# A change to a kernel

A Trainium2 kernel in raw Bass. Each change is traced through the code before it is run; then its result is given, and at the end why.

## The inputs

From the reference program:

~~~python
kernel_name = 'mk_gnn_preln_d4_gnn_r8_c592e9'
~~~

The reference program's inputs, by name, type and shape:

~~~text
x: float32 [2500, 256]
src: int32 [80000]
dst: int32 [80000]
edge_attr_256: float32 [80000, 256]
edge_type_8: int32 [80000]
L0_gnn_W_l: float32 [256, 256]
L0_gnn_W_r: float32 [256, 256]
L0_gnn_b_r: float32 [256]
L1_gnn_W1: float32 [256, 512]
L1_gnn_b1: float32 [512]
L1_gnn_bn_gamma: float32 [512]
L1_gnn_bn_beta: float32 [512]
L1_gnn_W2: float32 [512, 256]
L1_gnn_b2: float32 [256]
L1_gnn_ln_w: float32 [256]
L1_gnn_ln_b: float32 [256]
L1_gnn_gn_w: float32 [256]
L1_gnn_gn_b: float32 [256]
L1_gnn_gn_ms: float32 [256]
L2_gnn_weight: float32 [8, 256, 256]
L2_gnn_bias: float32 [256]
L3_gnn_W: float32 [256, 256]
L3_gnn_a_src: float32 [8, 32]
L3_gnn_a_dst: float32 [8, 32]
L3_gnn_gamma: float32 [256]
L3_gnn_beta: float32 [256]
~~~

## The kernel

This version passes the check below. Parts that the changes do not touch are left out, as marked.

~~~python
from contextlib import ExitStack
import concourse.bass as bass
from concourse import mybir
F32 = mybir.dt.float32
I32 = mybir.dt.int32
F16 = mybir.dt.float16
ALU = mybir.AluOpType
ACT = mybir.ActivationFunctionType
AX = mybir.AxisListType
def gnn_kernel(nc, a, out):
    N, D = a["x"].shape
    E = a["src"].shape[0]
    NW, WN = 20, 125
    GT, TE = 5, 128
    GE = GT * TE
    NG = E // GE
    RING = 5
    assert NW * WN == N and NG * GE == E and NG % RING == 0 and NG <= 128
    R = a["L2_gnn_weight"].shape[0]
    H, HD = a["L3_gnn_a_src"].shape
    DH = D + H
    D1 = a["L1_gnn_W1"].shape[1]
    KD, KH = D // 128, D1 // 128
    NC, CN = 5, N // 5
    EPS = 1e-5
    BIG = 1e30
    SLOPE = 0.2
    WEIGHT_LOADS = 20
    MM_STEPS = {0: 1, 2: R // 2, 3: 1}
    with ExitStack() as ctx:
        def sb(name, shape, dt=F32):
            return ctx.enter_context(nc.sbuf_tensor(name, shape, dt))
        def sem(name):
            return ctx.enter_context(nc.semaphore(name))
        h_table = [nc.dram_tensor(f"h_table{l}", (N, D), F32, kind="Internal").ap() for l in range(2)]
        xt_table = nc.dram_tensor("xt_table", (R * N, D), F32, kind="Internal").ap()
        start_table = nc.dram_tensor("start_table", (NG, GE), F32, kind="Internal").ap()
        hh_table = nc.dram_tensor("hh_table", (N, DH), F32, kind="Internal").ap()
        x = sb("x", [WN, NW, D])
        h = sb("h", [WN, NW, D])
        acc = sb("acc", [WN, NW, DH])
        stats = sb("stats", [WN, NW, 6])
        mean_var = sb("mean_var", [WN, NW, 2])
        rstd = sb("rstd", [WN, NW])
        shift = sb("shift", [WN, NW])
        stage = sb("stage", [128, RING * GT * (DH + D)])
        rows = stage[:, 0:RING * GT * DH].rearrange("p (r j c) -> p r j c", r=RING, j=GT)
        attr = stage[:, RING * GT * DH:].rearrange("p (r j c) -> p r j c", r=RING, j=GT)
        src_idx = sb("src_idx", [128, NG + RING, GT], I32)
        rel_idx = sb("rel_idx", [128, NG + RING, GT], I32)
        dst_f = sb("dst_f", [128, NG, GT])
        slot = sb("slot", [128, RING, GT], I32)
        spans = sb("spans", [1, 2, NG], I32)
        src_f = sb("src_f", [128, NG, GT])
        node_iota = sb("node_iota", [128, N])
        ident = sb("ident", [128, 128])
        ones = sb("ones", [128, 128])
        hT = sb("hT", [128, KD, N])
        scratch = hT[:].rearrange("p k n -> p (k n)")
        onehot_t = scratch[0:WN, 0:GE]
        penalty = scratch[0:WN, GE:2 * GE]
        msg = scratch[:, 2 * GE:2 * GE + GT * DH].rearrange("p (j c) -> p j c", j=GT)
        run = scratch[0:H, 2 * GE + GT * DH:3 * GE + GT * DH]
        tail = stage[:, RING * GT * DH:]
        diag = tail[:, 0:H * TE].rearrange("p (h e) -> p h e", h=H)
        masked = tail[0:WN, H * TE:2 * H * TE].rearrange("p (h e) -> p h e", h=H)
        starts = tail[0:H, 2 * H * TE:2 * H * TE + RING * GE].rearrange("p (r e) -> p r e", r=RING)
        last_f = sb("last_f", [128, NG, GT])
        last_max = sb("last_max", [128, GT, H + 1])
        seen = sb("seen", [WN, 1])
        tile_max = sb("tile_max", [WN, GT, H])
        node_ref = sb("node_ref", [WN, 2 * H])
        score = sb("score", [128, GT, H])
        s_dst = sb("s_dst", [WN, NW, H])
        run_max = sb("run_max", [WN, NW, H])
        decay = sb("decay", [WN, H])
        weight = sb("weight", [128, GT, H])
        z1T = stage[:, 0:KH * N].rearrange("p (k n) -> p k n", k=KH)
        nodes_b = sb("nodes_b", [WN, 2, 2 * D])
        nodesT_b = sb("nodesT_b", [128, 2, 4 * WN])
        onehot = [sb("onehot", [128, GT, WN])[:],
                  nodesT_b[:].rearrange("p b n -> p (b n)")[:, 0:GT * WN].rearrange("p (j n) -> p j n", j=GT)]
        xt_out = hT[0:WN, :, 0:R * D]
        hh_out = sb("hh_out", [WN, 2, DH])
        prod = sb("prod", [WN, 2, D])
        w0 = sb("w0", [128, 2 * KD, D])
        w1 = sb("w1", [128, KD, D1])
        w2 = sb("w2", [128, KH, D])
        w_rel = stage[:, RING * GT * (DH + D) - KD * R * D:].rearrange("p (k r d) -> p k r d", k=KD, r=R)
        w_att = sb("w_att", [128, KD, D])
        bias0 = sb("bias0", [WN, D])
        bias_rel = sb("bias_rel", [WN, D])
        gamma = sb("gamma", [WN, D])
        beta = sb("beta", [WN, D])
        a_src = sb("a_src", [WN, D])
        a_dst = sb("a_dst", [WN, D])
        v1 = sb("v1", [128, 3, KH])
        v2 = sb("v2", [128, 6, KD])
        st1 = sb("st1", [128, KH, NC, 6])
        mv1 = sb("mv1", [128, KH, 2])
        sc1 = sb("sc1", [128, 2, KH])
        st2 = sb("st2", [128, KD, NC, 6])
        mv2 = sb("mv2", [128, KD, 2])
        t2 = sb("t2", [128, 8, KD])
        g1 = sb("g1", [128, 4])
        psum = ctx.enter_context(nc.psum_tensor("psum", [128, 8 * 512], F32))
        bank = [psum[:, 512 * i:512 * i + 512] for i in range(8)]
        raw = stage[0:NG, 0:3 * GE].bitcast(I32).rearrange("p (a e) -> p a e", a=3)
        flt = stage[0:NG, 3 * GE:7 * GE].rearrange("p (a e) -> p a e", a=4)
        starts_g = stage[0:NG, 7 * GE:8 * GE]
        span_f = sb("span_f", [NG, 6])
        bounds = sb("bounds", [128, NW + RING + 1])
        cmp = sb("cmp", [NG, 2, NW - 1])
        rank = sb("rank", [NG, 7])
        src_g, rel_g, pos_g, win_g, above, inside, order = (scratch[0:NG, GE * k:GE * k + GE] for k in range(7))
        spare = stage[0:NG, 0:GE]
        iotas = scratch[:, 7 * GE:7 * GE + (NG * GT + 1 + TE) // 2].bitcast(F16)
        tile_iota, lane_iota = iotas[:, 0:NG * GT], iotas[:, NG * GT + 1:NG * GT + 1 + TE]
        zeros = sb("zeros", [128, 320])
        place_of_group = sb("place_of_group", [NG, 2])
        before = sb("before", [128, 128])
        reach = sb("reach", [NG, NW + 1])
        share = sb("share", [NG, NW])
        total = sb("total", [128, NW])
        offset = sb("offset", [128, NW])
        base = sb("base", [NG, NW + RING])
        moves = sb("moves", [128, 4, NG, GT])
        turn_t = scratch[:, 0:GT * 320].bitcast(F16).rearrange("p (j t) -> p j t", j=GT)
        turn_p = scratch[:, GT * 320:GT * 320 + GT * TE].bitcast(F16).rearrange("p (j k e) -> p j k e", j=GT, k=2)
        s_edges, s_x, s_w, s_const = sem("edges_loaded"), sem("x_loaded"), sem("weights_loaded"), sem("constants_ready")
        s_flt, s_lists_t, s_lists = sem("lists_float"), sem("lists_transposed"), sem("lists_ready")
        s_var = [sem(f"var_ready{l}") for l in range(5)]
        s_std = [sem(f"std_ready{l}") for l in range(5)]
        s_rstd = [sem(f"rstd_ready{l}") for l in range(5)]
        s_h = [sem(f"h_ready{l}") for l in range(4)]
        s_table = [sem(f"table_written{l}") for l in range(2)]
        s_x_new = {l: sem(f"x_new{l}") for l in (2, 3)}
        s_xt = [sem(f"xt_written{b}") for b in range(2)]
        s_hh = [sem(f"hh_written{b}") for b in range(2)]
        s_zero = [sem(f"acc_zero{l}") for l in range(4)]
        s_slot = [sem(f"slot_ready{l}") for l in range(4)]
        s_rows = [[sem(f"rows_gathered{l}_{b}") for b in range(RING)] for l in range(4)]
        s_attr = [sem(f"attr_loaded{b}") for b in range(RING)]
        s_onehot = [sem(f"onehot_ready{l}") for l in range(4)]
        s_sum = [sem(f"group_summed{l}") for l in range(4)]
        s_add, s_relu = sem("rows_added"), sem("rows_relu")
        s_nb, s_nt, s_ntc, s_mm, s_ev = ([sem(f"{n}{l}") for l in range(4)] for n in
                                         ("nodes_staged", "nodes_transposed", "nodesT_ready", "product_ready", "product_taken"))
        s_oht, s_ohtc, s_diag, s_spread, s_ref, s_back, s_arg, s_exp, s_msg, s_dec, s_dexp = (
            sem(n) for n in ("onehot_turned", "onehot_t_ready", "diag_ready", "scores_spread", "node_ref_ready",
                             "refs_at_edges", "exponent_ready", "exp_ready", "msg_ready", "decay_ready", "decay_exp"))
        s_z1p, s_z1, s_st1, s_sd1, s_bn, s_z1n = (sem(n) for n in ("z1_product", "z1_ready", "z1_stats", "z1_std", "bn_ready", "z1_normed"))
        s_z2p, s_z2, s_g = sem("z2_product"), sem("z2_ready"), sem("graph_sums_wanted")
        s_gp, s_sd, s_fin, s_ob, s_obt = sem("graph_sums"), sem("std_wanted"), sem("affine_ready"), sem("out_staged"), sem("out_transposed")
        s_sdr = sem("std_done")
        s_wrel = sem("w_rel_loaded")
        s_pen, s_pent, s_starts = sem("starts_ready"), sem("start_table_written"), [sem(f"starts_loaded{b}") for b in range(RING)]
        s_share, s_prefix, s_digits, s_digits_t, s_moves = (sem(n) for n in ("shares_ready", "shares_summed", "digits_ready", "digits_turned", "moves_ready"))
        s_turn, s_turned, s_perm, s_posi = sem("turns_ready"), sem("edges_turned"), sem("permuted_out"), sem("positions_ready")
# ... lines 160 to 163 left out
        def row_bc(v, n):
            return v.rearrange("(a d) -> a d", a=1).broadcast_to([n, v.shape[0]])
        def pairs(eng, step):
            for b in range(2):
                step(0, b, True)
            with eng.Fori(1, NW // 2) as i:
                for b in range(2):
                    step(i, b, False)
        def rings(eng, step):
            with eng.Fori(0, NG // RING) as i:
                for b in range(RING):
                    step(i, b)
        def each_window(eng, g, first_visit, further_visit, by=0):
            word = eng.value_load(spans[0:1, by, bass.ds(g, 1)], min_val=0, max_val=1024 + 32 * NW + NW - 1)
            why = "the list holds windows of nodes"
            first = nc.s_assert_within(eng.snap(word & 31), 0, NW - 1, skip_runtime_bounds_check_because=why)
            end = nc.s_assert_within(eng.snap((word >> 5) & 31), 1, NW, skip_runtime_bounds_check_because=why)
            mixed = eng.snap(word >> 10) if by == 0 else None
            first_visit(first, mixed)
            with eng.If(eng.snap(end - first) > 1):
                second = nc.s_assert_within(eng.snap(first + 1), 1, NW - 1, skip_runtime_bounds_check_because=why)
                with eng.Fori(second, end) as w:
                    further_visit(w, mixed)
        def ring_before(b):
            return (b - 1) % RING
        class Visits:
            def __init__(self, eng, steps=1):
                self.most = steps * NG * NW + 1
                self.eng, self.reg = eng, eng.alloc_register(f"visits_{nc.next_id()}")
                eng.reg_mov(self.reg, 0)
            def next(self):
                self.eng.reg_add(self.reg, self.reg, 1)
                return self.now()
            def now(self):
                return self.eng.snap(self.reg, min_val=1, max_val=self.most)
        def window(t, w):
            return t[:, bass.ds(w, 1), :].rearrange("p w d -> p (w d)")
        block = ctx.enter_context(nc.Block())
        @block.sync
        def _(sp):
# ... lines 204 to 228 left out
            sp.dma_start(h_table[1].rearrange("(w p) d -> p w d", p=WN), h[:]).then_inc(s_table[1], 16)
            attr_h = a["edge_attr_256"].rearrange("(g j p) d -> g p j d", j=GT, p=TE)
            for b in range(RING):
                sp.dma_start(attr[:, b, :, :], attr_h[b, :, :, :]).then_inc(s_attr[b], 16)
            with sp.Fori(0, NG // RING - 1) as i:
                for b in range(RING):
                    sp.wait_ge(s_add, RING * i + b + 1)
                    sp.dma_start(attr[:, b, :, :],
                                 attr_h[bass.ds(RING * i + RING + b, 1), :, :, :].rearrange("g p j d -> (g p) j d")
                                 ).then_inc(s_attr[b], 16)
            sp.wait_ge(s_z2p, KD * NC)
            for k in range(KD):
                sp.dma_start(w_rel[:, k, :, :], a["L2_gnn_weight"][:, 128 * k:128 * k + 128, :].rearrange("r p d -> p r d")
                             ).then_inc(s_wrel, 16)
            xt_h = xt_table.rearrange("(r w p) d -> w p r d", r=R, p=WN)
            def store_xt(i, b, first):
                sp.wait_ge(s_ev[2], R // 2 * (2 * i + b + 1))
                sp.dma_start(xt_h[bass.ds(2 * i + b, 1), :, :, :].rearrange("w p r d -> (w p) r d"),
                             xt_out[:, b, :].rearrange("p (r d) -> p r d", r=R)).then_inc(s_xt[b], 16)
            pairs(sp, store_xt)
            hh_h = hh_table.rearrange("(w p) d -> w p d", p=WN)
            def store_hh(i, b, first):
                sp.wait_ge(s_ev[3], 2 * i + b + 1)
                sp.dma_start(hh_h[bass.ds(2 * i + b, 1), :, :].rearrange("w p d -> (w p) d"),
                             hh_out[:, b, :]).then_inc(s_hh[b], 16)
            pairs(sp, store_hh)
            def load_starts(g, b):
                sp.dma_start(starts[:, b, :], start_table[bass.ds(g, 1), :].broadcast_to([H, GE])).then_inc(s_starts[b], 16)
            sp.wait_ge(s_x_new[2], 1)
            for b in range(RING):
                load_starts(b, b)
            with sp.Fori(0, NG // RING - 1) as i:
                for b in range(RING):
                    sp.wait_ge(s_slot[3], RING * i + b + RING + 1)
                    load_starts(RING * i + b + RING, b)
            sp.wait_ge(s_x_new[3], 1)
            sp.dma_start(out.rearrange("(w p) d -> p w d", p=WN), x[:]).then_inc(s_out, 16)
            sp.wait_ge(s_out, 16)
        @block.gpsimd
        def _(pool):
            nc.gpsimd.memset(ident[:], 0.0)
            nc.gpsimd.memset(ones[:], 1.0)
            nc.gpsimd.memset(src_idx[:, NG:, :], 0)
            nc.gpsimd.memset(rel_idx[:, NG:, :], 0)
            nc.gpsimd.memset(zeros[:], 0.0)
            nc.gpsimd.iota(place_of_group[:], [[GE - 1, 2]], base=0, channel_multiplier=GE, allow_small_or_imprecise_dtypes=True)
            nc.gpsimd.memset(before[:], 1.0)
            nc.gpsimd.memset(base[:], 0.0)
            nc.gpsimd.iota(tile_iota, [[1, NG * GT]], base=0, channel_multiplier=0, allow_small_or_imprecise_dtypes=True)
            nc.gpsimd.iota(lane_iota, [[1, TE]], base=0, channel_multiplier=0, allow_small_or_imprecise_dtypes=True)
            nc.gpsimd.iota(bounds[:], [[WN, NW + RING + 1]], base=0, channel_multiplier=0, allow_small_or_imprecise_dtypes=True)
            nc.gpsimd.iota(node_iota[:], [[1, N]], base=0, channel_multiplier=0, allow_small_or_imprecise_dtypes=True)
            pool.drain()
            nc.gpsimd.affine_select(out=before[:], in_=before[:], compare_op=ALU.is_gt, fill=0.0, base=0,
                                    pattern=[[1, 128]], channel_multiplier=-1)
            nc.gpsimd.affine_select(out=ident[:], in_=ident[:], compare_op=ALU.not_equal, fill=1.0, base=0,
                                    pattern=[[-1, 128]], channel_multiplier=1).then_inc(s_const, 1)
            nc.gpsimd.memset(acc[:], 0.0).then_inc(s_zero[0], 1)
            pool.wait_ge(s_lists, 1)
            pool.wait_ge(s_pent, 16)
            nc.gpsimd.memset(rows[:, :, :, D:D + 1], 1.0).then_inc(s_zero[0], 1)
            def gathers(l, table, width, written):
                for s, n in written:
                    pool.wait_ge(s, n)
                def step(i, b):
                    pool.wait_ge(s_slot[l], RING * i + b + 1)
                    pool.sem_inc(s_begun, 1)
                    for j in range(GT):
                        pool.indirect_dma_start(rows[:, b, j, 0:width], None, table,
                                                bass.IndirectOffsetOnAxis(ap=slot[:, b, j:j + 1], axis=0)
                                                ).then_inc(s_rows[l][b], 16)
                rings(pool, step)
            gathers(0, h_table[0], D, [(s_table[0], 16)])
            pool.wait_ge(s_nb[0], NW)
            nc.gpsimd.memset(acc[:], 0.0).then_inc(s_zero[1], 1)
            gathers(1, h_table[1], D, [(s_table[1], 16)])
            pool.wait_ge(s_perm, 1)
            nc.gpsimd.iota(moves[:, 2, :, :].rearrange("p g j -> p (g j)"), [[TE, NG * GT]], base=0, channel_multiplier=1,
                           allow_small_or_imprecise_dtypes=True).then_inc(s_posi, 1)
            pool.wait_ge(s_nb[1], NW)
            nc.gpsimd.memset(acc[:], 0.0).then_inc(s_zero[2], 1)
            gathers(2, xt_table, D, [(s_xt[b], 16 * NW // 2) for b in range(2)])
            pool.wait_ge(s_x_new[2], 1)
            nc.gpsimd.memset(acc[:], 0.0).then_inc(s_zero[3], 1)
            gathers(3, hh_table, DH, [(s_hh[b], 16 * NW // 2) for b in range(2)])
        @block.scalar
        def _(act):
            def normed(l):
                act.wait_ge(s_var[l], 1)
                nc.scalar.activation(rstd[:], rstd[:], ACT.Sqrt).then_inc(s_std[l], 1)
                act.wait_ge(s_rstd[l], 1)
                with act.Fori(0, NW) as w:
                    nc.scalar.activation(window(h, w), window(x, w), ACT.Relu,
                                         bias=shift[:, bass.ds(w, 1)], scale=rstd[:, bass.ds(w, 1)]).then_inc(s_h[l], 1)
            def turned(l, blocks):
                def step(i, b, first):
                    act.wait_ge(s_nt[l], 2 * i + b + 1)
                    if not first:
                        act.wait_ge(s_mm[l], MM_STEPS[l] * (2 * i + b - 1))
                    nc.scalar.activation(nodesT_b[:, b, 0:blocks * WN], bank[b][:, 0:blocks * WN], ACT.Copy
                                         ).then_inc(s_ntc[l], 1)
                pairs(act, step)
            normed(0)
            turned(0, 2 * KD)
            normed(1)
            def relu_rows(i, b):
                act.wait_ge(s_add, RING * i + b + 1)
                nc.scalar.activation(rows[:, b, :, 0:D], rows[:, b, :, 0:D], ACT.Relu).then_inc(s_relu, 1)
            rings(act, relu_rows)
            def keep_hT(i, b, first):
                act.wait_ge(s_nt[1], 2 * i + b + 1)
                nc.scalar.activation(hT[:, :, bass.ds(WN * (2 * i + b), WN)],
                                     bank[b][:, 0:KD * WN].rearrange("p (k n) -> p k n", k=KD), ACT.Copy
                                     ).then_inc(s_ntc[1], 1)
# ... lines 343 to 364 left out
            def final_relu(i, b, first):
                if not first:
                    act.wait_ge(s_obt, 2 * i + b - 1)
                for k in range(KD):
                    last = nc.scalar.activation(nodesT_b[:, b, WN * k:WN * k + WN], hT[:, k, bass.ds(WN * (2 * i + b), WN)],
                                                ACT.Relu, bias=t2[:, 7, k:k + 1], scale=t2[:, 6, k:k + 1])
                last.then_inc(s_ob, 1)
# ... lines 372 to 376 left out
            def attention(w, mixed):
                v = visits.next()
                act.wait_ge(s_oht, v)
                nc.scalar.activation(onehot_t[:, 0:4 * TE], bank[0][0:WN, :], ACT.Copy)
                nc.scalar.activation(onehot_t[:, 4 * TE:], bank[1][0:WN, 0:TE], ACT.Copy).then_inc(s_ohtc, 1)
                act.wait_ge(s_dec, v)
                nc.scalar.activation(decay[:], decay[:], ACT.Exp).then_inc(s_dexp, 1)
                act.wait_ge(s_arg, v)
                nc.scalar.activation(weight[:], score[:], ACT.Exp).then_inc(s_exp, 1)
# ... lines 386 to 392 left out
        def _(pe):
            pe.wait_ge(s_const, 1)
            pe.wait_ge(s_flt, 1)
            for i, part in enumerate((flt[:, 0, :], flt[:, 1, :], flt[:, 3, :])):
# ... lines 397 to 403 left out
            pe.wait_ge(s_share, 1)
            nc.tensor.matmul(bank[5][0:NG, 0:NW], before[0:NG, 0:NG], share[:], start=True, stop=True)
            nc.tensor.matmul(bank[5][:, NW:2 * NW], ones[0:NG, :], share[:], start=True, stop=True).then_inc(s_prefix, 1)
            def turn(l, blocks):
                def step(i, b, first):
                    pe.wait_ge(s_nb[l], 2 * i + b + 1)
                    if not first:
                        pe.wait_ge(s_ntc[l], 2 * i + b - 1)
                    for k in range(blocks):
                        last = nc.tensor.transpose(bank[b][:, WN * k:WN * k + WN], nodes_b[:, b, 128 * k:128 * k + 128],
                                                   ident[0:WN, 0:WN])
                    last.then_inc(s_nt[l], 1)
                return step
            def two_steps(first_step, second_step):
                for b in range(2):
                    first_step(0, b, True)
                for b in range(2):
                    second_step(0, b, True)
                with pe.Fori(1, NW // 2) as i:
                    for b in range(2):
                        first_step(i, b, False)
                    for b in range(2):
                        second_step(i, b, False)
            def sums(l, width, ready, after=lambda i, b: None):
                visits = Visits(pe)
                nc.tensor.matmul(bank[6][0:WN, 0:width], ident[:, 0:WN], zeros[:, 0:width], start=True, stop=True).then_inc(s_sum[l], 1)
                def step(i, b):
                    def visit(w, mixed):
                        pe.wait_ge(s_onehot[l], visits.next())
                        for j in range(GT):
                            last = nc.tensor.matmul(bank[6 + b % 2][0:WN, 0:width], onehot[b % 2][:, j, :], rows[:, b, j, 0:width],
                                                    start=(j == 0), stop=(j == GT - 1))
                        last.then_inc(s_sum[l], 1)
                    ready(i, b)
                    each_window(pe, RING * i + b, visit, visit, by=int(l == 2))
                    after(i, b)
# ... lines 440 to 451 left out
            def products0(i, b, first):
                pe.wait_ge(s_ntc[0], 2 * i + b + 1)
                if not first:
                    pe.wait_ge(s_ev[0], 2 * i + b - 1)
                for k in range(2 * KD):
                    last = nc.tensor.matmul(bank[2 + b][0:WN, 0:D], nodesT_b[:, b, WN * k:WN * k + WN], w0[:, k, :],
                                            start=(k == 0), stop=(k == 2 * KD - 1))
                last.then_inc(s_mm[0], 1)
            two_steps(turn(0, 2 * KD), products0)
            HALF = (NG * GT + 1) // 2
            def permute(j_stat, j_mov, start, stop):
                for k in range(2):
                    for part in range(2):
                        n = min(HALF, NG * GT - HALF * part)
                        last = nc.tensor.matmul(bank[2 * k + part][:, 0:n], j_stat(k), j_mov(HALF * part, n), start=start, stop=stop)
                return last
            pe.wait_ge(s_ntc[0], NW)
            pe.wait_ge(s_ev[0], NW)
            permute(lambda k: ident[:], lambda o, n: zeros[:, 0:n], True, False).then_inc(s_turned, 1)
            def permute_group(i, b):
                pe.wait_ge(s_turn, RING * i + b + 1)
                for j in range(GT):
                    last = permute(lambda k: turn_p[:, j, k, :], lambda o, n: turn_t[:, j, o:o + n], False, False)
                last.then_inc(s_turned, 1)
            sums(1, D, lambda i, b: pe.wait_ge(s_relu, RING * i + b + 1), permute_group)
            permute(lambda k: ident[:], lambda o, n: zeros[:, 0:n], False, True).then_inc(s_turned, 1)
            pe.wait_ge(s_perm, 1)
            pairs(pe, turn(1, KD))
            pe.wait_ge(s_ntc[1], NW)
            def z1_chunk(c, first):
                for m in range(KH):
                    if not first:
                        pe.wait_ge(s_z1, KH * (c - 1) + m + 1)
                    for k in range(KD):
                        last = nc.tensor.matmul(bank[2 + m][:, 0:CN], w1[:, k, 128 * m:128 * m + 128],
                                                hT[:, k, bass.ds(CN * c, CN)], start=(k == 0), stop=(k == KD - 1))
                    last.then_inc(s_z1p, 1)
            z1_chunk(0, True)
            with pe.Fori(1, NC) as c:
                z1_chunk(c, False)
            pe.wait_ge(s_z1n, KH)
            def z2_chunk(c, first):
                for m in range(KD):
                    if not first:
                        pe.wait_ge(s_z2, KD * (c - 1) + m + 1)
                    for k in range(KH):
                        last = nc.tensor.matmul(bank[m][:, 0:CN], w2[:, k, 128 * m:128 * m + 128],
                                                z1T[:, k, bass.ds(CN * c, CN)], start=(k == 0), stop=(k == KH - 1))
                    last.then_inc(s_z2p, 1)
            z2_chunk(0, True)
            with pe.Fori(1, NC) as c:
                z2_chunk(c, False)
            for n in range(2):
                pe.wait_ge(s_g, n + 1)
                nc.tensor.matmul(bank[4][:, 0:1], ones[:], g1[:, n:n + 1], start=True, stop=True).then_inc(s_gp, 1)
            def out_back(i, b, first):
                pe.wait_ge(s_ob, 2 * i + b + 1)
                if not first:
                    pe.wait_ge(s_ev[1], 2 * i + b - 1)
                for k in range(KD):
                    last = nc.tensor.transpose(bank[2 + b][0:WN, 128 * k:128 * k + 128],
                                               nodesT_b[:, b, WN * k:WN * k + WN], ident[:])
                last.then_inc(s_obt, 1)
            pairs(pe, out_back)
            def products2(i, b, first):
                pe.wait_ge(s_ntc[2], 2 * i + b + 1)
                for q in range(R // 2):
                    if not (first and b == 0):
                        pe.wait_ge(s_ev[2], R // 2 * (2 * i + b - 1) + q + 1)
                    for k in range(KD):
                        last = nc.tensor.matmul(bank[2 + q][0:WN, :], nodesT_b[:, b, WN * k:WN * k + WN],
                                                w_rel[:, k, 2 * q:2 * q + 2, :].rearrange("p r d -> p (r d)"),
                                                start=(k == 0), stop=(k == KD - 1))
                    last.then_inc(s_mm[2], 1)
# ... lines 526 to 531 left out
            def products3(i, b, first):
                pe.wait_ge(s_ntc[3], 2 * i + b + 1)
                if not first:
                    pe.wait_ge(s_ev[3], 2 * i + b - 1)
                for k in range(KD):
                    last = nc.tensor.matmul(bank[2 + b][0:WN, 0:D], nodesT_b[:, b, WN * k:WN * k + WN], w_att[:, k, :],
                                            start=(k == 0), stop=(k == KD - 1))
                last.then_inc(s_mm[3], 1)
            two_steps(turn(3, KD), products3)
            visits, tiles, fast = Visits(pe), Visits(pe, GT), Visits(pe)
            def weighted_sum(b):
                for j in range(GT):
                    last = nc.tensor.matmul(bank[6 + b % 2][0:WN, 0:DH], onehot[b % 2][:, j, :], msg[:, j, :], start=(j == 0),
                                            stop=(j == GT - 1))
                last.then_inc(s_sum[3], 1)
            def turn_scores(b):
                for j in range(GT):
                    last = nc.tensor.transpose(psum[0:H, 1024 + TE * j:1024 + TE * j + TE], rows[:, b, j, D:DH], ident[:])
                last.then_inc(s_sT, 1)
            def turn_onehots(b):
                for j in range(GT):
                    last = nc.tensor.transpose(bank[j // 4][0:WN, TE * (j % 4):TE * (j % 4) + TE], onehot[b % 2][:, j, :], ident[:])
                last.then_inc(s_oht, 1)
            def highest_by_scan(b):
                u = fast.next()
                pe.wait_ge(s_run, u)
                pe.sem_inc(s_scanned, 1)
                for j in range(GT):
                    last = nc.tensor.transpose(bank[5][:, H * j:H * j + H], run[:, TE * j:TE * j + TE], ident[0:H, 0:H])
                last.then_inc(s_runT, 1)
                pe.wait_ge(s_lastv, u)
                for j in range(GT):
                    last = nc.tensor.matmul(bank[5][0:WN, 64:64 + H + 1], onehot[b % 2][:, j, :], last_max[:, j, :], start=(j == 0), stop=(j == GT - 1))
                last.then_inc(s_nmax, 1)
            def highest_by_mask(b):
                for j in range(GT):
                    pe.wait_ge(s_diag, tiles.next())
                    for q in range(2):
                        last = nc.tensor.matmul(bank[2 + q][0:WN, :], onehot[b % 2][:, j, :],
                                                diag[:, 4 * q:4 * q + 4, :].rearrange("p h e -> p (h e)"), start=True, stop=True)
                    last.then_inc(s_spread, 1)
            nc.tensor.matmul(bank[6][0:WN, 0:DH], ident[:, 0:WN], zeros[:, 0:DH], start=True, stop=True).then_inc(s_sum[3], 1)
            def attention(b, before, apart):
                def visit(w, mixed):
                    v = visits.next()
                    if not apart:
                        pe.wait_ge(s_msg, v)
                        weighted_sum(before)
                    turn_scores(b)
                    pe.wait_ge(s_onehot[3], v)
                    turn_onehots(b)
                    def sum_before():
                        if apart:
                            pe.wait_ge(s_msg, v)
                            weighted_sum(before)
                    with pe.If(mixed > 0):
                        sum_before()
                        highest_by_mask(b)
                    with pe.Else():
                        highest_by_scan(b)
                        sum_before()
                    pe.wait_ge(s_ohtc, v)
                    pe.wait_ge(s_ref, v)
                    for j in range(GT):
                        last = nc.tensor.matmul(bank[4][:, 2 * H * j:2 * H * j + 2 * H], onehot_t[:, TE * j:TE * j + TE],
                                                node_ref[:], start=True, stop=True)
                    last.then_inc(s_back, 1)
                return visit
            def step3(i, b):
                pe.wait_ge(s_rows[3][b], 16 * GT * (i + 1))
                before = ring_before(b)
                each_window(pe, RING * i + b, attention(b, before, before % 2 != b % 2), attention(b, b, False))
            rings(pe, step3)
            pe.wait_ge(s_msg, visits.next())
            weighted_sum(RING - 1)
        @block.vector
        def _(dve):
            V = nc.vector
            dve.wait_ge(s_edges, 48)
            V.tensor_copy(flt[:, 0:3, :], raw[:])
            dve.drain()
            V.tensor_tensor(flt[:, 3, 0:GE - 1], flt[:, 0, 0:GE - 1], flt[:, 0, 1:GE], ALU.not_equal)
            V.memset(flt[:, 3, GE - 1:GE], 1.0).then_inc(s_flt, 1)
            V.scalar_tensor_tensor(rel_g, flt[:, 2, :], float(N), flt[:, 0, :], ALU.mult, ALU.add)
            V.tensor_copy(src_g, flt[:, 1, :])
            dve.drain()
            V.tensor_tensor(flt[:, 2, 0:GE - 1], flt[:, 0, 0:GE - 1], flt[:, 0, 1:GE], ALU.is_gt)
            V.tensor_reduce(span_f[:, 0:1], flt[:, 0, :], AX.X, ALU.min)
            V.tensor_reduce(span_f[:, 1:2], flt[:, 0, :], AX.X, ALU.max)
            dve.drain()
            V.memset(starts_g[:, 0:1], -BIG)
            V.tensor_scalar(starts_g[:, 1:GE], flt[:, 3, 0:GE - 1], -BIG, None, ALU.mult).then_inc(s_pen, 1)
            V.tensor_reduce(rank[:, 6:7], flt[:, 2, 0:GE - 1], AX.X, ALU.max)
            dve.wait_ge(s_const, 1)
            dve.drain()
            def span(windows):
                for q in range(2):
                    V.tensor_scalar(cmp[:, q, :], windows, span_f[:, q:q + 1], None, ALU.is_le)
                dve.drain()
                V.tensor_reduce(rank[:, 0:2], cmp[:], AX.X, ALU.add)
                dve.drain()
                V.tensor_scalar(rank[:, 2:3], rank[:, 1:2], 1.0, 32.0, ALU.add, ALU.mult)
                dve.drain()
                V.tensor_tensor(span_f[:, 2:3], rank[:, 2:3], rank[:, 0:1], ALU.add)
                dve.drain()
            span(bounds[0:NG, 1:NW])
            V.scalar_tensor_tensor(span_f[:, 2:3], rank[:, 6:7], 1024.0, span_f[:, 2:3], ALU.mult, ALU.add).then_inc(s_flt, 1)
            dve.wait_ge(s_lists_t, 1)
            for i, t in enumerate((dst_f, src_idx, last_f)):
                for j in range(GT):
                    q = i * GT + j
                    V.tensor_copy(t[:, 0:NG, j], bank[q // 4][:, 128 * (q % 4):128 * (q % 4) + NG])
            dve.wait_ge(s_lists_t, 2)
            V.tensor_copy(spans[0:1, 0, :], bank[4][0:1, 0:NG]).then_inc(s_lists, 1)
            def statistics(w, of):
                V.bn_stats(stats[:, bass.ds(w, 1), :].rearrange("p w s -> p (w s)"), of)
            def norm(l):
                dve.drain()
                for w in range(NW):
                    V.bn_aggr(mean_var[:, w, :], stats[:, w, :])
                dve.drain()
                V.tensor_scalar_add(rstd[:], mean_var[:, :, 1], EPS).then_inc(s_var[l], 1)
                dve.wait_ge(s_std[l], 1)
                V.reciprocal(rstd[:], rstd[:])
                dve.drain()
                V.scalar_tensor_tensor(shift[:], mean_var[:, :, 0], -1.0, rstd[:], ALU.mult, ALU.mult).then_inc(s_rstd[l], 1)
            def fill_slot(idx, g, b, l):
                V.tensor_copy(slot[:, b, :], idx[:, bass.ds(g, 1), :].rearrange("p g j -> p (g j)")).then_inc(s_slot[l], 1)
            def onehots(g, w, l, q, nodes=dst_f):
                V.tensor_tensor(onehot[q], node_iota[:, bass.ds(w * WN, WN)].rearrange("p (j n) -> p j n", j=1).broadcast_to([128, GT, WN]),
                                nodes[:, bass.ds(g, 1), :].rearrange("p g (j n) -> p (g j) n", n=1).broadcast_to([128, GT, WN]),
                                ALU.is_equal).then_inc(s_onehot[l], 1)
            def window_register():
                reg = dve.alloc_register(f"window_{nc.next_id()}")
                dve.reg_mov(reg, 0)
                return reg
            def held(reg):
                return nc.s_assert_within(dve.snap(reg), 0, NW - 1, skip_runtime_bounds_check_because="it holds a window of nodes")
            def hold(reg, w):
                dve.reg_add(reg, dve.snap(w), 0)
            def sums(l, width, idx, before, after=lambda i, b: None):
                for b in range(RING - 1):
                    fill_slot(idx, b, b, l)
                visits, pending = Visits(dve), window_register()
                nodes = src_f if l == 2 else dst_f
                dve.wait_ge(s_zero[l], 1)
                def add_pending(b):
                    w = held(pending)
                    dve.drain()
                    dve.wait_ge(s_sum[l], visits.now())
                    V.tensor_tensor(acc[:, bass.ds(w, 1), 0:width].rearrange("p w d -> p (w d)"),
                                    acc[:, bass.ds(w, 1), 0:width].rearrange("p w d -> p (w d)"),
                                    bank[6 + b % 2][0:WN, 0:width], ALU.add)
                def step(i, b):
                    g = RING * i + b
                    last = ring_before(b)
                    before(i, b)
                    def first_visit(w, mixed):
                        visits.next()
                        if last % 2 != b % 2:
                            onehots(g, w, l, b % 2, nodes)
                            add_pending(last)
                        else:
                            add_pending(last)
                            onehots(g, w, l, b % 2, nodes)
                        hold(pending, w)
                        fill_slot(idx, g + RING - 1, last, l)
                    def further_visit(w, mixed):
                        visits.next()
                        add_pending(b)
                        onehots(g, w, l, b % 2, nodes)
                        hold(pending, w)
                    each_window(dve, g, first_visit, further_visit, by=int(l == 2))
                    after(i, b)
                rings(dve, step)
                visits.next()
                add_pending(RING - 1)
            dve.wait_ge(s_x, 16)
            with dve.Fori(0, NW) as w:
                statistics(w, window(x, w))
            norm(0)
            V.memset(reach[:, 0:1], float(GE))
            V.memset(reach[:, NW:NW + 1], 0.0)
            with dve.Fori(1, NW) as w:
                V.tensor_scalar(above, src_g, bounds[0:NG, bass.ds(w, 1)], None, ALU.is_ge)
                dve.drain()
                V.tensor_reduce(reach[:, bass.ds(w, 1)], above, AX.X, ALU.add)
                dve.drain()
            V.memset(pos_g, 0.0)
            V.memset(win_g, 0.0)
            dve.drain()
            V.tensor_tensor(share[:], reach[:, 0:NW], reach[:, 1:NW + 1], ALU.subtract).then_inc(s_share, 1)
            dve.wait_ge(s_prefix, 1)
            V.tensor_copy(total[:], bank[5][:, NW:2 * NW])
            dve.drain()
            V.tensor_tensor_scan(offset[:], total[:], zeros[:, 0:NW], 0.0, ALU.add, ALU.add)
            dve.drain()
            V.tensor_tensor(offset[:], offset[:], total[:], ALU.subtract)
            dve.drain()
            V.scalar_tensor_tensor(base[:, 0:NW], bank[5][0:NG, 0:NW], -1.0, offset[0:NG, :], ALU.add, ALU.add)
            dve.drain()
            def rank_edges(i, b):
                if b:
                    return
                w = bass.ds(i, 1)
                V.tensor_scalar(above, src_g, bounds[0:NG, bass.ds(i + 1, 1)], None, ALU.is_ge)
                dve.drain()
                V.scalar_tensor_tensor(inside, src_g, bounds[0:NG, w], above, ALU.is_ge, ALU.subtract)
                V.tensor_tensor(win_g, win_g, above, ALU.add)
                dve.drain()
                V.tensor_tensor_scan(order, inside, zeros[0:NG, 0:1].broadcast_to([NG, GE]), base[:, w], ALU.add, ALU.add)
                dve.drain()
                V.tensor_tensor(order, order, inside, ALU.mult)
# ... lines 745 to 779 left out
            def stage0(i, b, first):
                if not first:
                    dve.wait_ge(s_nt[0], 2 * i + b - 1)
                w = 2 * i + b
                V.tensor_scalar(nodes_b[:, b, 0:D], acc[:, bass.ds(w, 1), 0:D].rearrange("p w d -> p (w d)"),
                                rstd[:, bass.ds(w, 1)], None, ALU.mult)
                V.tensor_copy(nodes_b[:, b, D:2 * D], window(h, w)).then_inc(s_nb[0], 1)
            def take0(i, b, first):
                w = 2 * i + b
                dve.wait_ge(s_mm[0], w + 1)
                V.tensor_tensor(prod[:, b, :], bank[2 + b][0:WN, 0:D], bias0[:], ALU.add).then_inc(s_ev[0], 1)
                dve.drain()
                V.tensor_tensor(window(x, w), window(x, w), prod[:, b, :], ALU.add)
                dve.drain()
                statistics(w, window(x, w))
            dve.wait_ge(s_w, 16 * WEIGHT_LOADS)
            def staged_and_taken(stage_, take):
                for b in range(2):
                    stage_(0, b, True)
                for b in range(2):
                    take(0, b, True)
                with dve.Fori(1, NW // 2) as i:
                    for b in range(2):
                        stage_(i, b, False)
                    for b in range(2):
                        take(i, b, False)
            staged_and_taken(stage0, take0)
            norm(1)
            def add_attr(i, b):
                dve.wait_ge(s_rows[1][b], 16 * GT * (i + 1))
                dve.wait_ge(s_attr[b], 16 * (i + 1))
                V.tensor_tensor(rows[:, b, :, 0:D], rows[:, b, :, 0:D], attr[:, b, :, :], ALU.add).then_inc(s_add, 1)
            def turn_edges(i, b):
                g = RING * i + b
                dve.wait_ge(s_turned, g + 1)
                for j in range(GT):
                    lane, tile, low, high = (moves[:, k, bass.ds(g, 1), j] for k in range(4))
                    V.tensor_scalar(turn_t[:, j, 0:NG * GT], tile_iota, tile, None, ALU.is_equal)
                    V.tensor_scalar(turn_p[:, j, 0, :], lane_iota, lane, low, ALU.is_equal, ALU.mult)
                    last = V.tensor_scalar(turn_p[:, j, 1, :], lane_iota, lane, high, ALU.is_equal, ALU.mult)
                last.then_inc(s_turn, 1)
            sums(1, D, src_idx, add_attr, turn_edges)
            dve.wait_ge(s_turned, NG + 2)
            HALF = (NG * GT + 1) // 2
# ... lines 824 to 828 left out
            def stage1(i, b, first):
                if not first:
                    dve.wait_ge(s_nt[1], 2 * i + b - 1)
                w = 2 * i + b
                V.tensor_tensor(nodes_b[:, b, 0:D], acc[:, bass.ds(w, 1), 0:D].rearrange("p w d -> p (w d)"),
                                window(h, w), ALU.add).then_inc(s_nb[1], 1)
# ... lines 835 to 850 left out
            dve.drain()
            V.tensor_tensor(sc1[:, 1, :], v1[:, 2, :], sc1[:, 1, :], ALU.subtract).then_inc(s_bn, 1)
            with dve.Fori(0, NC) as c:
                for m in range(KD):
# ... lines 855 to 865 left out
            dve.drain()
            V.tensor_scalar(t2[:, 0, :], mean, g1[:, 2:3], None, ALU.subtract)
            dve.drain()
            V.tensor_tensor(t2[:, 1, :], t2[:, 0, :], t2[:, 0, :], ALU.mult)
# ... lines 870 to 885 left out
            dve.drain()
            V.tensor_tensor(t2[:, 4, :], t2[:, 3, :], t2[:, 4, :], ALU.subtract)
            V.tensor_tensor(t2[:, 5, :], t2[:, 2, :], t2[:, 2, :], ALU.mult)
            dve.drain()
# ... lines 890 to 903 left out
            dve.drain()
            V.tensor_tensor(t2[:, 7, :], t2[:, 7, :], t2[:, 1, :], ALU.subtract).then_inc(s_fin, 1)
            def take1(i, b, first):
                w = 2 * i + b
                dve.wait_ge(s_obt, w + 1)
                V.tensor_tensor(prod[:, b, :], bank[2 + b][0:WN, 0:D], window(h, w), ALU.add).then_inc(s_ev[1], 1)
                dve.drain()
                V.tensor_tensor(window(x, w), window(x, w), prod[:, b, :], ALU.add)
                dve.drain()
                statistics(w, window(x, w))
            pairs(dve, take1)
            norm(2)
            def stage_h(l):
                def step(i, b, first):
                    dve.wait_ge(s_h[l], 2 * i + b + 1)
                    if not first:
                        dve.wait_ge(s_nt[l], 2 * i + b - 1)
                    V.tensor_copy(nodes_b[:, b, 0:D], window(h, 2 * i + b)).then_inc(s_nb[l], 1)
                return step
            def take2(i, b, first):
                if not first:
                    dve.wait_ge(s_xt[b], 16 * i)
                for q in range(R // 2):
                    dve.wait_ge(s_mm[2], R // 2 * (2 * i + b) + q + 1)
                    V.tensor_copy(xt_out[:, b, 2 * D * q:2 * D * q + 2 * D], bank[2 + q][0:WN, :]).then_inc(s_ev[2], 1)
# ... lines 929 to 953 left out
            dve.drain()
            V.tensor_tensor(acc[:, :, 0:D], acc[:, :, 0:D], bias_rel[:].rearrange("p (a d) -> p a d", a=1).broadcast_to([WN, NW, D]),
                            ALU.add)
            dve.drain()
# ... lines 958 to 986 left out
            def weigh(b, v):
                dve.wait_ge(s_exp, v)
                V.tensor_copy(msg[:, :, D:DH], weight[:])
                V.tensor_tensor(msg[:, :, 0:D].rearrange("p j (h d) -> p j h d", h=H),
                                rows[:, b, :, 0:D].rearrange("p j (h d) -> p j h d", h=H),
                                weight[:].rearrange("p j (h e) -> p j h e", e=1).broadcast_to([128, GT, H, HD]), ALU.mult
                                ).then_inc(s_msg, 1)
            def shrink(w, v):
                dve.wait_ge(s_dexp, v)
                mine = acc[:, bass.ds(w, 1), :].rearrange("p w d -> p (w d)")
                V.tensor_tensor(heads(mine[:, 0:D]), heads(mine[:, 0:D]),
                                decay[:].rearrange("p (h d) -> p h d", d=1).broadcast_to([WN, H, HD]), ALU.mult)
                V.tensor_tensor(mine[:, D:DH], mine[:, D:DH], decay[:], ALU.mult)
                dve.drain()
            def add(w, b, v):
                mine = acc[:, bass.ds(w, 1), :].rearrange("p w d -> p (w d)")
                dve.wait_ge(s_sum[3], v)
                V.tensor_tensor(mine, mine, bank[6 + b % 2][0:WN, 0:DH], ALU.add)
                dve.drain()
            def attention(i, b):
# ... lines 1007 to 1009 left out
                def scan(u):
                    dve.wait_ge(s_sT, u)
                    V.tensor_tensor_scan(run, starts[:, b, :], psum[0:H, 1024:1024 + GE], -BIG, ALU.add, ALU.max
                                         ).then_inc(s_run, 1)
                def highest_by_scan(v, w_before, weigh_before):
# ... lines 1015 to 1019 left out
                    V.tensor_tensor(last_max[:, :, 0:H], bank[5][:, 0:GT * H].rearrange("p (j h) -> p j h", j=GT),
                                    is_last.broadcast_to([128, GT, H]), ALU.mult)
                    V.tensor_copy(last_max[:, :, H:H + 1], is_last).then_inc(s_lastv, 1)
                    shrink(w_before, v)
# ... lines 1024 to 1027 left out
                def highest_by_mask(v, w_before, weigh_before):
# ... lines 1029 to 1033 left out
                    for j in range(GT):
                        s_src = rows[:, b, j, D:DH].rearrange("p (h e) -> p h e", e=1).broadcast_to([128, H, TE])
                        V.tensor_tensor(diag, ident[:].rearrange("p (h e) -> p h e", h=1).broadcast_to([128, H, TE]), s_src,
                                        ALU.mult).then_inc(s_diag, 1)
                        dve.drain()
                        dve.wait_ge(s_spread, tiles.next())
                        pen = penalty[:, TE * j:TE * j + TE].rearrange("p (h e) -> p h e", h=1).broadcast_to([WN, 4, TE])
                        for q in range(2):
                            V.tensor_tensor(masked[:, 4 * q:4 * q + 4, :],
# ... lines 1043 to 1047 left out
                def visit(before, apart):
                    def body(w, mixed):
# ... lines 1050 to 1055 left out
                        def weigh_before():
                            if apart:
                                weigh(before, v)
# ... lines 1059 to 1070 left out
                        dve.drain()
                        V.tensor_tensor(decay[:], window(run_max, w), node_ref[:, H:2 * H], ALU.subtract).then_inc(s_dec, 1)
                        dve.drain()
                        V.tensor_copy(window(run_max, w), node_ref[:, H:2 * H])
# ... lines 1075 to 1082 left out
                        dve.drain()
                        V.tensor_tensor(score[:], score[:], back[:, :, H:2 * H], ALU.subtract)
                        dve.drain()
                        V.tensor_scalar_min(score[:], score[:], 0.0).then_inc(s_arg, 1)
                        hold(pending, w)
                    return body
                each_window(dve, g, visit(last, last % 2 != b % 2), visit(b, False))
            rings(dve, attention)
# ... lines 1091 to 1099 left out
            V.tensor_tensor(acc[:, :, 0:D].rearrange("p w (h d) -> p w h d", h=H),
                            acc[:, :, 0:D].rearrange("p w (h d) -> p w h d", h=H),
                            s_dst[:].rearrange("p w (h d) -> p w h d", d=1).broadcast_to([WN, NW, H, HD]), ALU.mult)
            dve.drain()
            V.tensor_tensor(h[:], acc[:, :, 0:D], h[:], ALU.add)
# ... lines 1105 to 1111 left out
            dve.drain()
            all_windows = lambda t: t[:].rearrange("p (a d) -> p a d", a=1).broadcast_to([WN, NW, D])
            V.tensor_tensor(h[:], h[:], all_windows(gamma), ALU.mult)
            dve.drain()
# ... lines 1116 to 1122 left out
_INPUTS = ["x", "src", "dst", "edge_attr_256", "edge_type_8", "L0_gnn_W_l", "L0_gnn_W_r", "L0_gnn_b_r", "L1_gnn_W1",
# ... lines 1124 to 1126 left out
_TRANSPOSED = ("L0_gnn_W_l", "L0_gnn_W_r")
def kernel(**inputs):
# ... lines 1129 to 1134 left out
    for name in _INPUTS:
# ... lines 1136 to 1138 left out
        aps[name] = nc.dram_tensor(f"in_{name}", v.shape, mb.dt.from_np(v.dtype), kind="ExternalInput").ap()
    out = nc.dram_tensor("out_x", arrays["in_x"].shape, mb.dt.float32, kind="ExternalOutput").ap()
    gnn_kernel(nc, aps, out)
    r = run(nc, [arrays], core_ids=[0])
    return r.results[0]["out_x"]
~~~

## The check

Each version is built for the chip and then run in the instruction-level simulator with its race detector on. The run must end, and the outputs must be finite and agree with the reference within bounds. A version can fail by a data race, a semaphore race, a deadlock, NaN or inf, wrong values, a read of memory that it has not written, or a refusal by the build. The simulator fills memory that was never written with NaN and refuses most reads of bytes that still belong to an earlier tile.

## Change 1, to the kernel above

~~~diff
--- before.py
+++ after.py
@@ -52,7 +52,7 @@
         slot = sb("slot", [128, RING, GT], I32)
         spans = sb("spans", [1, 2, NG], I32)
         src_f = sb("src_f", [128, NG, GT])
-        node_iota = sb("node_iota", [128, N])
+        node_iota = sb("node_iota", [128, WN])
         ident = sb("ident", [128, 128])
         ones = sb("ones", [128, 128])
         hT = sb("hT", [128, KD, N])
@@ -105,6 +105,7 @@
         g1 = sb("g1", [128, 4])
         psum = ctx.enter_context(nc.psum_tensor("psum", [128, 8 * 512], F32))
         bank = [psum[:, 512 * i:512 * i + 512] for i in range(8)]
+        lane_of = bank[7][:, 384:384 + WN]
         raw = stage[0:NG, 0:3 * GE].bitcast(I32).rearrange("p (a e) -> p a e", a=3)
         flt = stage[0:NG, 3 * GE:7 * GE].rearrange("p (a e) -> p a e", a=4)
         starts_g = stage[0:NG, 7 * GE:8 * GE]
@@ -277,7 +278,7 @@
             nc.gpsimd.iota(tile_iota, [[1, NG * GT]], base=0, channel_multiplier=0, allow_small_or_imprecise_dtypes=True)
             nc.gpsimd.iota(lane_iota, [[1, TE]], base=0, channel_multiplier=0, allow_small_or_imprecise_dtypes=True)
             nc.gpsimd.iota(bounds[:], [[WN, NW + RING + 1]], base=0, channel_multiplier=0, allow_small_or_imprecise_dtypes=True)
-            nc.gpsimd.iota(node_iota[:], [[1, N]], base=0, channel_multiplier=0, allow_small_or_imprecise_dtypes=True)
+            nc.gpsimd.iota(node_iota[:], [[1, WN]], base=0, channel_multiplier=0, allow_small_or_imprecise_dtypes=True)
             pool.drain()
             nc.gpsimd.affine_select(out=before[:], in_=before[:], compare_op=ALU.is_gt, fill=0.0, base=0,
                                     pattern=[[1, 128]], channel_multiplier=-1)
@@ -607,6 +608,8 @@
         @block.vector
         def _(dve):
             V = nc.vector
+            dve.wait_ge(s_const, 1)
+            V.tensor_copy(lane_of, node_iota[:])
             dve.wait_ge(s_edges, 48)
             V.tensor_copy(flt[:, 0:3, :], raw[:])
             dve.drain()
@@ -658,9 +661,11 @@
             def fill_slot(idx, g, b, l):
                 V.tensor_copy(slot[:, b, :], idx[:, bass.ds(g, 1), :].rearrange("p g j -> p (g j)")).then_inc(s_slot[l], 1)
             def onehots(g, w, l, q, nodes=dst_f):
-                V.tensor_tensor(onehot[q], node_iota[:, bass.ds(w * WN, WN)].rearrange("p (j n) -> p j n", j=1).broadcast_to([128, GT, WN]),
-                                nodes[:, bass.ds(g, 1), :].rearrange("p g (j n) -> p (g j) n", n=1).broadcast_to([128, GT, WN]),
-                                ALU.is_equal).then_inc(s_onehot[l], 1)
+                V.scalar_tensor_tensor(onehot[q],
+                                       nodes[:, bass.ds(g, 1), :].rearrange("p g (j n) -> p (g j) n", n=1).broadcast_to([128, GT, WN]),
+                                       bounds[:, bass.ds(w, 1)],
+                                       lane_of.rearrange("p (j n) -> p j n", j=1).broadcast_to([128, GT, WN]),
+                                       ALU.subtract, ALU.is_equal).then_inc(s_onehot[l], 1)
             def window_register():
                 reg = dve.alloc_register(f"window_{nc.next_id()}")
                 dve.reg_mov(reg, 0)
~~~

### Trace

1. The diff, hunk by hunk.
 - `node_iota` shrinks from `[128, N]` to `[128, WN]`, that is from 2500 to 125 columns.
 - A new name, `lane_of = bank[7][:, 384:384 + WN]`, covers PSUM bank 7, columns 384 to 508, on all 128 partitions.
 - The Pool iota for `node_iota` now counts 0 to 124.
 - The vector block starts with `dve.wait_ge(s_const, 1)` and a copy of `node_iota` into `lane_of`.
 - `onehots` becomes a `scalar_tensor_tensor`. It takes `nodes` as in0, `bounds[:, bass.ds(w, 1)]` as scalar and `lane_of` as in1, with subtract then is_equal.

2. Sizes. N = NW * WN = 20 * 125 = 2500. The table loses 2375 * 4 = 9500 bytes per partition and nothing in SBUF grows. `psum` already covers all eight banks, and 384 + 125 = 509 stays below 512. Space is not a concern.

3. Is `node_iota` complete when the new copy reads it? The iota is issued before `pool.drain()`, and `.then_inc(s_const, 1)` hangs on the last `affine_select` after that drain. `dve.wait_ge(s_const, 1)` therefore covers it. The Pool instructions before that increment wait on nothing, so the early wait cannot form a cycle. The later `dve.wait_ge(s_const, 1)` remains and is already met.

4. Is the new arithmetic the same test? `bounds` is an iota with step WN and NW + RING + 1 = 26 columns, so column w holds 125w.
 - For w = 0, dst 7 gives 7 - 0 = 7, equal to lane 7.
 - For w = 10, dst 1300 gives 1300 - 1250 = 50, lane 50.
 - For w = 19, dst 2499 gives 2499 - 2375 = 124, lane 124. A dst outside the window gives a negative number or one of at least 125 and matches no lane.
 All values are small integers, exact in fp32. For l = 2 the same holds with `src_f`. The printed lines never rewrite `bounds`.

5. Legality of the operands. in0 and the scalar are in SBUF, and in1 is the only PSUM tensor input. The Trainium skill's PSUM page allows a VectorE instruction one PSUM tensor input, and pointer scalars do not count. The write into `lane_of` is fp32, a 4-byte dtype. The GpSimd engine writes only the SBUF `node_iota`, never `lane_of`. The shapes agree: [128, GT, WN] on both tensor inputs and the output. This closes.

6. Do matmuls destroy the lane values? In `sums` PE writes `bank[6 + b % 2][0:WN, 0:width]`, which for bank 7 is columns 0 to D - 1. In `weighted_sum` it is columns 0 to DH - 1. `products2` fills `bank[2 + q][0:WN, :]` with two D-wide blocks, so 2D fits in 512, D is at most 256, and the columns below 384 are enough if H is small. `start=True` clears bits of the whole bank, not data. The printed transposes and `permute` use banks 0 to 5. The bytes survive.

7. Bytes are disjoint, but is the bank? `lane_of` lies in bank 7, which is also the accumulator for odd b. PE writes partitions 0 to 124, touching all four quadrants. DVE reads partitions 0 to 127 of `lane_of`. Any unordered overlap is an access to the same bank and quadrants by two engines. The Trainium skill's PSUM page states that this raises `PSUM_COLLISION` even at disjoint columns, and that readers mostly get wrong data.

8. Layer 0, one visit per group, i = 0.
 - b = 0: last = 4 and 4 % 2 equals 0 % 2, so `add_pending(4)` comes first. It waits s_sum >= 1, which is PE's zeros matmul into bank 6. `onehots` then reads bank 7, with PE idle on it.
 - b = 1: last = 0 and the parities differ, so `onehots` runs first. PE may be summing group 0, into bank 6. Bank 7 is read while bank 6 is written, which is clean. Then `add_pending(0)` waits s_sum >= 2.
 - b = 2: last = 1 and the parities differ. `onehots(g, w, l, 0, nodes)` is issued before `add_pending(1)`, whose wait is s_sum >= 3. Group 1's five matmuls go to `bank[6 + 1 % 2]`, bank 7, and increment s_sum to 3 only at the end.

9. Does anything else order the b = 2 read against group 1's matmuls? PE starts those after `pe.wait_ge(s_onehot[l], visits.next())` with value 2, met by b = 1's `onehots`, and after that group's rows are ready. DVE from there does `add_pending(0)`, `hold` and `fill_slot`, then enters step 2. Its latest wait on PE is s_sum >= 2. The `before` argument for layer 0 is in a left-out line. For layer 1 it is printed: `add_attr` waits for rows and attributes of group b, not for s_sum. PE's group-1 matmuls wait on s_relu of group 1. Neither side waits for the other, so the pair is unordered in layer 1 on the printed lines alone.

10. The rest of the ring. At b = 3, last = 2, the PE sum being made is in bank 6 and the read in bank 7 is clean. At b = 4, last = 3, bank 7 is written by group 3 while `onehots` reads `lane_of`: the same conflict. For a middle trip, i = 1, b = 2 is g = 7, and group 6 (b = 1) is in bank 7. It repeats to the last ring. Further visits run `add_pending(b)` before `onehots`, so they are ordered. Only a window span of more than one visit changes which visit of the previous group is still in flight; the final one is still unwaited.

11. Was this safe before? The old `onehots` read only SBUF, so issuing it during the previous group's sum touched no PSUM. The ping-pong of banks 6 and 7 kept DVE's `acc` reads away from PE's writes. The new in1 operand removes that separation. In layer 3, `body` is partly left out and adds nothing to the decision.

12. Weighing. Lane values, arithmetic, operand rules and the early wait all hold. No new semaphore increment or cycle exists, and stale-data values would follow only from a collision. The fault met first is in layer 0 or 1: VectorE reading `lane_of` in bank 7 while TensorE sums an odd-b group into bank 7, with no wait between. It should be reported as a PSUM bank conflict. The remaining doubt is whether the detector compares banks or only bytes, since the columns are disjoint.

Verdict before the run: it fails with a data race (chance of passing: 14 in 100).

### Result

The version failed with a data race.

~~~text
PsumBankConflict: PSUM bank conflict (core 0): DVE READ(psum) and the earlier PE WRITE(psum) both use PSUM bank 7, partitions 0-31, and nothing orders them: the earlier instruction is PE instruction #29 and engine DVE is only synchronized with PE instructions through #24.
Prior Instruction I-1511 :  PE Matmult out=[dt.float32@psum_set+3584:[[4096, 125], [1, 257]]] in=[dt.float32@stage_set+2376:[[13000, 128], [1, 257]], dt.float32@nodesT_b_set+500:[[1000, 128], [1, 125]]] start_tensor_calc=False stop_tensor_calc=True tile_size=(128, 128) tile_position=(0, 0)  update:S[group_summed0]++1
Current Instruction I-4191 : DVE TensorScalarPtr out=[dt.float32@onehot_set:[[625, 128], [1, 625]]] in=[dt.float32@dst_f_set:R[DVE_tmp_4196][[625, 128], [1, 5], [0, 125]], dt.float32@bounds_set:R[DVE_tmp_4202][[26, 128], [1, 1]], dt.float32@psum_set+3968:[[4096, 128], [0, 5], [1, 125]]] op0=AluOpType.subtract reverse0=False op1=AluOpType.is_equal reverse1=False apply_transpose=False is_tensor_scalar_addr=False is_scalar_tensor_tensor=True is_tensor_tensor_scan=False negate_second_output=False  update:S[onehot_ready0]++1
~~~

## Trying a fix

Step 8 found it: for b = 2, `onehots` reads `lane_of` (psum 3968, bank 7) while group 1's matmul, PE #29, writes psum 3584; DVE is synchronized only through #24, group 0's last. The lane row must leave PSUM, because `sums` alternates banks 6 and 7 and `products2` overwrites others.

~~~diff
--- before.py
+++ after.py
@@ -106,5 +106,5 @@
         psum = ctx.enter_context(nc.psum_tensor("psum", [128, 8 * 512], F32))
         bank = [psum[:, 512 * i:512 * i + 512] for i in range(8)]
-        lane_of = bank[7][:, 384:384 + WN]
+        lane_of = node_iota[:]
         raw = stage[0:NG, 0:3 * GE].bitcast(I32).rearrange("p (a e) -> p a e", a=3)
         flt = stage[0:NG, 3 * GE:7 * GE].rearrange("p (a e) -> p a e", a=4)
@@ -609,6 +609,4 @@
         def _(dve):
             V = nc.vector
-            dve.wait_ge(s_const, 1)
-            V.tensor_copy(lane_of, node_iota[:])
             dve.wait_ge(s_edges, 48)
             V.tensor_copy(flt[:, 0:3, :], raw[:])
~~~

`onehots` again reads only SBUF, so no odd group's sum can meet it in bank 7. The 125-column table and the subtract-and-compare test stay, and no tensor grows. The later `dve.wait_ge(s_const, 1)` still precedes every use of `node_iota` and `bounds` in printed lines. All inputs start at partition 0, and no semaphore count changes. The remaining risk is a left-out line that rewrites `bounds` or uses the old wide table, which is unlikely. Chance of passing: 90 in 100.

The patched version passed the check.

The run confirms that the conflict is gone and that the 125-column table with the subtract-and-compare test gives right values; the patched version was not run on a chip. The patch cures the fault, adds no wait, and gives up the PSUM copy of the lane row. "must leave PSUM" in the cause is too strong: within `sums`, calling `add_pending(last)` before `onehots` for every group would also order the reads of bank 7. Layer 3 has no idle bank to move the row to: the printed TensorE lines use all eight banks, so there its reads would need to be ordered against those writes. That `bounds` stays intact in left-out lines was a guess.

## Why change 1 failed

The rule, from the message and the Trainium skill's PSUM page, is that two engines on the same bank and quadrant need ordering even at disjoint columns. Before the change `onehots` read only SBUF, so its reads needed no wait on the previous group's sum when it was issued ahead of `add_pending(last)`. A chip would be harmed when the accesses overlap: the skill gives `PSUM_COLLISION` and mostly wrong data for the reader (not run).

The trace in hindsight. The forecast was right. Step 8 decided it, with step 7's bank rule.

Step 6 is false in "columns 0 to D - 1": the layer 0 matmul in the message is 257 wide, columns 0 to 256, still below 384.

Step 9 is false for layer 1 in "Its latest wait on PE is s_sum >= 2". The printed `turn_edges` of group 1 then waits s_turned >= 2, met by group 0's permute, so group 1's sum stays unordered.

Step 9 left layer 0's `before` open, and the result settles it: nothing there orders the pair. Step 12's doubt is settled too: the detector compares banks, not only bytes.

To carry over. When a constant operand moves from SBUF into a spare part of a PSUM bank, list every access by another engine to any column of that bank in the same quadrants, here the matmuls, and check that each read is ordered against it, above all reads deliberately issued before the wait on the previous sum.
